# A change to a kernel

A Trainium2 kernel in raw Bass. Each change is traced through the code before it is run; then its result is given, and at the end why.

## The inputs

From the reference program:

~~~python
kernel_name = 'mk_adj_resnorm_d1_adj_r2_cd0312'
_drawn_inputs = setup_inputs
def setup_inputs(seed: int=0):
    np.random.seed(seed)
    _w = jnp.asarray
    def _rec_inputs():
        import jax
        import jax.numpy as jnp
        _gk = jax.random.key(seed)
        x = -0.000929 + 1 * jax.random.normal(jax.random.fold_in(_gk, 1), (2048, 256), jnp.float32)
        _a = jax.random.bernoulli(jax.random.fold_in(_gk, 2), 0.00390625, (2048, 2048))
        _af = _a.astype(jnp.float32)
        _af = _af * jax.random.uniform(jax.random.fold_in(_gk, 3), (2048, 2048), jnp.float32, 0.05, 5.22011)
        adj = _af
        return (x, adj)
    x, adj = _rec_inputs()
    def _L0_gnn_setup():
        import jax, jax.numpy as jnp
        import numpy as np
        N = 1024
        HID = 256
        H = 8
        key = jax.random.key(seed)
        ks = jax.random.split(key, 8)
        x = jax.random.normal(ks[0], (N, HID), dtype=jnp.float32)
        sp = jax.random.normal(ks[1], (N, N), dtype=jnp.float32)
        zero_mask = jax.random.uniform(ks[2], (N, N)) < 0.2
        spatial_encoding = jnp.where(zero_mask, 0.0, sp)
        edge_encoding = jax.random.normal(ks[3], (N, N), dtype=jnp.float32)
        s = 1.0 / np.sqrt(HID)
        Wq = jax.random.normal(ks[4], (HID, HID * H), dtype=jnp.float32) * s
        Wk = jax.random.normal(ks[5], (HID, HID * H), dtype=jnp.float32) * s
        Wv = jax.random.normal(ks[6], (HID, HID * H), dtype=jnp.float32) * s
        Wout = jax.random.normal(ks[7], (HID * H, HID), dtype=jnp.float32) * (1.0 / np.sqrt(HID * H))
        return {'x': x, 'spatial_encoding': spatial_encoding, 'edge_encoding': edge_encoding, 'Wq': Wq, 'Wk': Wk, 'Wv': Wv, 'Wout': Wout}
    _L0_gnn_all = _L0_gnn_setup()
    _L0_gnn_in = {k: v for k, v in _L0_gnn_all.items() if k in ('Wq', 'Wk', 'Wv', 'Wout')}
    del _L0_gnn_all
    return {'x': x, 'adj': adj, 'L0_gnn_Wq': _L0_gnn_in['Wq'], 'L0_gnn_Wk': _L0_gnn_in['Wk'], 'L0_gnn_Wv': _L0_gnn_in['Wv'], 'L0_gnn_Wout': _L0_gnn_in['Wout']}
def setup_inputs(seed=0):
    import zlib
    import numpy as np
    out = dict(_drawn_inputs(seed))
    spreads = {}
    factors = {}
    for name, (base, spread) in spreads.items():
        noise = np.random.default_rng([zlib.crc32(name.encode()), seed]).standard_normal(out[name].shape)
        drawn = base * np.exp(spread * noise) if base else spread * noise
        out[name] = jnp.asarray(drawn.astype(out[name].dtype))
    for name, factor in factors.items():
        out[name] = (out[name] * factor).astype(out[name].dtype)
    return out
~~~

## The kernel

This version passes the check below. Parts that the changes do not touch are left out, as marked.

~~~python
from contextlib import ExitStack
import concourse.bass as bass
from concourse import mybir
F32 = mybir.dt.float32
F32R = mybir.dt.float32r
ALU = mybir.AluOpType
ACT = mybir.ActivationFunctionType
AX_X = mybir.AxisListType.X
P = 128
BANK = 512
HI, LO = 0, 1
BIG = 2.0 ** 100
FLOOR = -1.0e6
NO_FLOOR = -(2.0 ** 120)
LOWEST = -3.0e38
EPS = 1e-5
def columns(w, c, size):
    return w.rearrange("(k p) n -> p k n", p=P)[:, :, bass.ds(c * size, size)]
def graph_attention_layernorm(nc, x, adj, wq, wk, wv, wout, out):
    N, D = x.shape
    H = wq.shape[1] // D
    C = N // (N // H)
    R = N // H
    KC = D // P
    HALVES = R // P
    TILES = C * HALVES
    BANKS = N // BANK
    TPB = BANK // P
    SCALE = float(D) ** -0.5
    assert C == H and KC == 2 and HALVES == 2 and BANKS == 4 and BANK == KC * R
    with ExitStack() as ctx:
        def sem(name):
            return ctx.enter_context(nc.semaphore(name))
        def sbuf(name, shape, dt=F32, where=ctx):
            return where.enter_context(nc.sbuf_tensor(name, shape, dt))
        m_dram = nc.dram_tensor("m_dram", [TILES, P, N], F32, kind="Internal").ap()
# ... lines 37 to 42 left out
        w_split = {n: sbuf(n, [P, 2, KC, D], F32R) for n in ("w_q", "w_k", "w_v")}
        before = ExitStack()
# ... lines 45 to 47 left out
            raw_wout = sbuf("raw_" + what, [P, KC, D], where=before)
            raw_x.append(raw_wout)
        raw_x.pop()
        before.close()
        xt = [sbuf(f"xt{par}", [P, 2, KC, D], F32R) for par in range(2)]
        w_out = sbuf("w_out", [P, 2, KC, D], F32R)
        raw = {n: sbuf("raw_" + n, [P, KC, D]) for n in ("w_q", "w_k", "w_v")}
        m_sb = sbuf("m_sb", [P, BANKS, BANK])
        t_p = sbuf("t_p", [P, N])
        zero_mark = sbuf("zero_mark", [P, BANK], mybir.dt.uint8)
        small = sbuf("small", [P, 160])
        taken = [0]
        def part_of_small(n):
            taken[0] += n
            return small[:, taken[0] - n:taken[0]]
        bank_max = part_of_small(BANKS + 1)
        neg_max, row_sum, floor_exp, denom, rdenom = (part_of_small(1) for _ in range(5))
        chunk_count = part_of_small(BANKS)
        count = part_of_small(TILES)
        no_mask = part_of_small(TILES + 1)
        bn = part_of_small(6)
        mean_var = part_of_small(2 * TILES).rearrange("p (t s) -> p t s", s=2)
        var_eps, std, rstd, newton = (part_of_small(TILES) for _ in range(4))
        bank = [ctx.enter_context(nc.psum_tensor(f"bank{b}", [P, BANK], F32)) for b in range(8)]
        score_bank, pt_bank, y_bank, proj_bank = bank[0:4], bank[4:6], bank[6], bank[7]
        x_loaded, xt_turned, xt_hi, xt_lo = sem("x_loaded"), sem("xt_turned"), sem("xt_hi"), sem("xt_lo")
        wout_loaded, wout_hi, wout_lo = sem("wout_loaded"), sem("wout_hi"), sem("wout_lo")
        y_init = sem("y_init")
        m_loaded = [sem(f"m_loaded{b}") for b in range(BANKS)]
        q_done, k_done, vt_done, v_done = sem("q_done"), sem("k_done"), sem("vt_done"), sem("v_done")
        q_hi, k_hi, vt_hi, v_hi = sem("q_hi"), sem("k_hi"), sem("vt_hi"), sem("v_hi")
        q_lo, k_lo, vt_lo, v_lo = sem("q_lo"), sem("k_lo"), sem("vt_lo"), sem("v_lo")
        scores_done, scored = sem("scores_done"), sem("scored")
        w_hi = {n: sem("hi_" + n) for n in raw}
        w_lo = {n: sem("lo_" + n) for n in raw}
        raw_loaded = {n: sem("loaded_raw_" + n) for n in raw}
        adj_loaded = [sem(f"adj_loaded{i}") for i in range(BANKS)]
        marked, m_chunk, counted, m_stored = sem("marked"), sem("m_chunk"), sem("counted"), sem("m_stored")
        floor_copied, max_ready, exp_done, floor_done = (sem("floor_copied"), sem("max_ready"), sem("exp_done"),
                                                         sem("floor_done"))
        denom_ready, rdenom_ready = sem("denom_ready"), sem("rdenom_ready")
        floors_ready = sem("floors_ready")
        turned, pt_hi, pt_lo = sem("turned"), sem("pt_hi"), sem("pt_lo")
        y_done, y_half, y_added = sem("y_done"), sem("y_half"), sem("y_added")
        adj_rows = adj.rearrange("(f p c) j -> c f p j", f=HALVES, c=C)
        x_tokens = x.rearrange("(f p c) e -> f p c e", f=HALVES, c=C)
        out_tokens = out.rearrange("(f p c) e -> f p c e", f=HALVES, c=C)
        y_tokens = y_acc[:].rearrange("p (c f) e -> p f c e", f=HALVES)
        TERMS = [(a, b, k) for k in range(KC) for a, b in ((HI, HI), (HI, LO), (LO, HI))]
        def project(dst, left, right):
            for o in range(2):
                for i, (a, b, k) in enumerate(TERMS):
                    mm = nc.tensor.matmul(dst[:, o * R:(o + 1) * R], left[:, a, k, o * P:(o + 1) * P],
                                          right[:, b, k, :], start=(i == 0), stop=(i == len(TERMS) - 1))
            return mm
# ... lines 103 to 108 left out
        def turn_x(pe, par, bank_of_x, loads):
            pe.wait_ge(x_loaded, loads)
            for kc in range(KC):
                for f in range(HALVES):
                    mm = nc.tensor.transpose(bank_of_x[:, kc * R + f * P:kc * R + (f + 1) * P],
                                             raw_x[par][:, f, kc * P:(kc + 1) * P], ident[:])
            mm.then_inc(xt_turned, 1)
        def hi_of(act, done, value, dst, src, hi_sem, scale=1.0):
            act.wait_ge(done, value)
            nc.scalar.activation(dst, src, ACT.Copy, scale=scale).then_inc(hi_sem, 1)
        def exp_tile(act, value):
            act.wait_ge(max_ready, value)
            nc.scalar.activation(t_p[:], t_p[:], ACT.Exp, bias=neg_max, scale=1.0,
                                 accum_out=row_sum).then_inc(exp_done, 1)
            nc.scalar.activation(floor_exp, bank_max[:, BANKS:BANKS + 1], ACT.Exp, bias=neg_max,
                                 scale=1.0).then_inc(floor_done, 1)
        def hi_w(act, name, src, loads_sem, loads, used, uses):
            act.wait_ge(loads_sem, loads)
            if uses is not None:
                act.wait_ge(used, uses)
            nc.scalar.activation(w_split[name][:, HI], src, ACT.Copy).then_inc(w_hi[name], 1)
        def hi_wout(act, pieces):
            act.wait_ge(wout_loaded, pieces * 16)
            nc.scalar.activation(w_out[:, HI], raw_wout[:], ACT.Copy).then_inc(wout_hi, 1)
        def lo_w(pool, name, src, value):
            pool.wait_ge(w_hi[name], value)
            nc.gpsimd.tensor_tensor(w_split[name][:, LO], src, w_split[name][:, HI].bitcast(F32),
                                    ALU.subtract).then_inc(w_lo[name], 1)
        def lo_wout(pool, value):
            pool.wait_ge(wout_hi, value)
            nc.gpsimd.tensor_tensor(w_out[:, LO], raw_wout[:], w_out[:, HI].bitcast(F32),
                                    ALU.subtract).then_inc(wout_lo, 1)
        def lo_of(dve, hi_sem, value, dst, hi, src, lo_sem, scale=None):
            dve.wait_ge(hi_sem, value)
            if scale is None:
                ins = nc.vector.tensor_tensor(dst, src, hi.bitcast(F32), ALU.subtract)
            else:
                ins = nc.vector.scalar_tensor_tensor(out=dst, in0=src, scalar=scale, in1=hi.bitcast(F32),
                                                     op0=ALU.mult, op1=ALU.subtract)
            ins.then_inc(lo_sem, 1)
        def score(b, tile):
            if b == 0:
                nc.vector.tensor_scalar(bank_max[:, BANKS:BANKS + 1], no_mask[:, bass.ds(tile, 1)], FLOOR, None,
                                        ALU.add).then_inc(floor_copied, 1)
            nc.vector.tensor_tensor_reduce(out=t_p[:, b * BANK:(b + 1) * BANK], in0=score_bank[b][:],
                                           in1=m_sb[:, b, :], scale=2.0, scalar=LOWEST, op0=ALU.add,
                                           op1=ALU.max, accum_out=bank_max[:, b:b + 1]).then_inc(scored, 1)
        def row_max(dve, value, floors):
            dve.wait_ge(floor_copied, floors)
            dve.wait_ge(scored, value)
            nc.vector.tensor_reduce(neg_max, bank_max, AX_X, ALU.max, negate=True).then_inc(max_ready, 1)
        def m_made(v):
            first = {0: m_sb[:].rearrange("p b k -> p (b k)"), 2: t_p[:]}
            return first.get(v, m_build[:]) if isinstance(v, int) else m_build[:]
        def build_chunk(dve, v, q):
            rows = BANK // C
            s4 = v * BANKS if isinstance(v, int) else dve.snap(v * BANKS)
            dve.wait_ge(adj_loaded[q], v * 16 + 16)
            if not (isinstance(v, int) and v == 0 and q == 0):
                dve.wait_ge(m_chunk, s4 + q if q else s4)
            nc.vector.tensor_scalar(zero_mark[:], adj_chunk[q][:], 0.0, None, ALU.is_equal, ALU.add,
                                    accum_out=chunk_count[:, q:q + 1]).then_inc(marked, 1)
            dve.wait_ge(marked, s4 + (q + 1))
            if q == 0 and isinstance(v, int) and v == 3:
                dve.wait_ge(m_stored, 16 * 2)
            if q == 0 and not (isinstance(v, int) and v <= 3):
                dve.wait_ge(m_stored, v * 16)
            nc.vector.scalar_tensor_tensor(
                out=m_made(v).rearrange("p (c r) -> p c r", c=C)[:, :, q * rows:(q + 1) * rows],
                in0=zero_mark[:].rearrange("p (r c) -> p c r", c=C), scalar=-BIG,
                in1=adj_chunk[q][:].rearrange("p (r c) -> p c r", c=C),
                op0=ALU.mult, op1=ALU.add).then_inc(m_chunk, 1)
            if q == BANKS - 1:
                nc.vector.tensor_reduce(count[:, bass.ds(v, 1)], chunk_count, AX_X, ALU.add).then_inc(counted, 1)
                dve.wait_ge(counted, v + 1)
                nc.vector.tensor_scalar(no_mask[:, bass.ds(v, 1)], count[:, bass.ds(v, 1)], 0.0, NO_FLOOR,
                                        ALU.is_equal, ALU.mult).then_inc(floors_ready, 1)
        def k_part(k_both, part, c):
            return k_both[:, part, :, bass.ds(c * R, R)]
        def v_part(v_both, part, c):
            return v_both[:, bass.ds(c * HALVES, HALVES), part, :]
        def halves(bank_ap):
            return bank_ap[:].rearrange("p (o r) -> p o r", o=2)
        def rows_of(w, h):
            return w[bass.ds(h * R, R), :].rearrange("(a p) e -> p a e", p=P)
        def load_x(sp, par, h):
            sp.dma_start(raw_x[par][:], rows_of(x, h)).then_inc(x_loaded, 16)
        def load_wout(sp, h):
            sp.dma_start(raw_wout[:], rows_of(wout, h)).then_inc(wout_loaded, 16)
        def load_raw(sp, name, c):
            w = {"w_q": wq, "w_k": wk, "w_v": wv}[name]
            sp.dma_start(raw[name][:], columns(w, c, D)).then_inc(raw_loaded[name], 16)
        def load_adj(sp, q, c, f):
            sp.dma_start(adj_chunk[q][:], adj_rows[c, f][:, q * BANK:(q + 1) * BANK]).then_inc(adj_loaded[q], 16)
        def store_m(sp, tile):
            sp.dma_start(m_dram[tile], m_made(tile)).then_inc(m_stored, 16)
        def load_m(sp, b, tile):
            sp.dma_start(m_sb[:, b, :], m_dram[tile][:, b * BANK:(b + 1) * BANK]).then_inc(m_loaded[b], 16)
        early = ExitStack()
        places, adj_chunk = [], []
        def place():
            places.append(sbuf(f"place{len(places)}", [P, KC, D], where=early))
# ... lines 211 to 214 left out
        for _ in range(TILES - BANKS):
# ... lines 216 to 220 left out
        PT_SLOTS = 2
        pt = [sbuf(f"pt_{'hl'[part]}", [P, PT_SLOTS, BANK], F32R) for part in (HI, LO)]
        EARLY_TILES = 4
        early_w = {("w_v", c): places[2 * c] for c in range(C)}
# ... lines 225 to 227 left out
        ident_ready, ident_filled, no_mask_copied = sem("ident_ready"), sem("ident_filled"), sem("no_mask_copied")
        w_src = {"w_k": wk, "w_q": wq, "w_v": wv}
        k_bank, vt_banks, x_banks, v_bank = score_bank[0], pt_bank, score_bank[1:3], proj_bank
        with nc.Block() as block:
            @block.sync
            def _(sp):
                def load_early(name, c):
                    sp.dma_start(early_w[name, c][:], columns(w_src[name], c, D)).then_inc(early_loaded[name, c], 16)
                load_x(sp, 0, 0)
                load_early("w_v", 0)
                load_early("w_k", 0)
                load_wout(sp, 0)
                load_early("w_v", 1)
                for q in range(BANKS // 2):
                    load_adj(sp, q, 0, 0)
                load_early("w_k", 1)
                sp.wait_ge(x_loaded, 16)
                load_x(sp, 1, 1)
                for q in range(BANKS // 2, BANKS):
                    load_adj(sp, q, 0, 0)
                for c in range(2, C):
                    load_early("w_v", c)
                    load_early("w_k", c)
                load_early("w_q", 0)
                load_raw(sp, "w_q", 1)
                load_raw(sp, "w_k", 0)
                load_raw(sp, "w_v", 0)
                for t in range(EARLY_TILES):
                    for q in range(BANKS):
                        sp.wait_ge(m_chunk, t * BANKS + q + 1)
                        load_adj(sp, q, (t + 1) // 2, (t + 1) % 2)
                    if t:
                        sp.wait_ge(m_stored, 16 * t)
                    store_m(sp, t)
                sp.wait_ge(v_done, C)
                load_wout(sp, 1)
                sp.wait_ge(m_stored, 16 * 2)
                for b in range(BANKS):
                    sp.wait_ge(scored, b + 1)
                    load_m(sp, b, 1)
                for f in range(HALVES):
                    sp.dma_start(y_tokens[:, f], x_tokens[f]).then_inc(y_init, 16)
            @block.gpsimd
            def _(pool):
                nc.gpsimd.memset(t_p[:, 0:P], 1.0).then_inc(ident_filled, 1)
                pool.wait_ge(ident_filled, 1)
                nc.gpsimd.affine_select(out=ident[:], in_=t_p[:, 0:P], compare_op=ALU.is_equal, fill=0.0, base=0,
                                        pattern=[[-1, P]], channel_multiplier=1).then_inc(ident_ready, 1)
                lo_w(pool, "w_v", early_w["w_v", 0][:], 1)
                lo_w(pool, "w_k", early_w["w_k", 0][:], 1)
                lo_w(pool, "w_v", early_w["w_v", 1][:], 2)
                lo_wout(pool, 1)
                for c in range(1, C):
                    lo_w(pool, "w_k", early_w["w_k", c][:], c + 1)
                    if c + 1 < C:
                        lo_w(pool, "w_v", early_w["w_v", c + 1][:], c + 2)
                lo_w(pool, "w_q", early_w["w_q", 0][:], 1)
            @block.scalar
            def _(act):
                def hi_early(name, c, used):
                    hi_w(act, name, early_w[name, c][:], early_loaded[name, c], 16, used, c if c else None)
                def hi_x(c):
                    hi_of(act, xt_turned, c + 1, xt[c][:, HI], halves(x_banks[c]), xt_hi)
                hi_x(0)
                hi_early("w_v", 0, vt_done)
                hi_early("w_k", 0, k_done)
                hi_early("w_v", 1, vt_done)
                hi_of(act, vt_done, 1, vt_split[:, HI], halves(vt_banks[0]), vt_hi)
                hi_wout(act, 1)
                for c in range(C):
                    hi_of(act, k_done, c + 1, k_part(k0, HI, c), halves(k_bank), k_hi)
                    if c + 1 < C:
                        hi_early("w_k", c + 1, k_done)
                    if c + 2 < C:
                        hi_early("w_v", c + 2, vt_done)
                    act.wait_ge(v_done, c + 1)
                    if c + 1 < C:
                        hi_of(act, vt_done, c + 2, vt_split[:, HI], halves(vt_banks[(c + 1) % 2]), vt_hi)
                    hi_of(act, v_done, c + 1, v_part(v0, HI, c), halves(v_bank), v_hi)
                    if c == 1:
                        hi_x(1)
                    if c == C - 2:
                        hi_early("w_q", 0, q_done)
                hi_of(act, q_done, 1, q_split[:, HI], halves(y_bank), q_hi, SCALE / 2)
                exp_tile(act, 1)
            @block.vector
            def _(dve):
                def lo_x(c):
                    lo_of(dve, xt_hi, c + 1, xt[c][:, LO], xt[c][:, HI], halves(x_banks[c]), xt_lo)
                lo_x(0)
                lo_of(dve, vt_hi, 1, vt_split[:, LO], vt_split[:, HI], halves(vt_banks[0]), vt_lo)
                for c in range(C):
                    lo_of(dve, k_hi, c + 1, k_part(k0, LO, c), k_part(k0, HI, c), halves(k_bank), k_lo)
                    build_chunk(dve, c // 2, 2 * (c % 2))
                    if c + 1 < C:
                        lo_of(dve, vt_hi, c + 2, vt_split[:, LO], vt_split[:, HI], halves(vt_banks[(c + 1) % 2]), vt_lo)
                    lo_of(dve, v_hi, c + 1, v_part(v0, LO, c), v_part(v0, HI, c), halves(v_bank), v_lo)
                    if c == 1:
                        lo_x(1)
                    if c == C - 1:
                        lo_of(dve, q_hi, 1, q_split[:, LO], q_split[:, HI], halves(y_bank), y_added, SCALE / 2)
                    build_chunk(dve, c // 2, 2 * (c % 2) + 1)
                nc.vector.tensor_copy(no_mask[:, TILES:TILES + 1], no_mask[:, 0:1]).then_inc(no_mask_copied, 1)
                dve.wait_ge(m_stored, 16 * 3)
                for b in range(BANKS):
                    dve.wait_ge(scores_done, b + 1)
                    score(b, 0)
                row_max(dve, BANKS, 1)
            @block.tensor
            def _(pe):
                def early_vt(c):
                    pe.wait_ge(w_lo["w_v"], c + 1)
                    if c >= 2:
                        pe.wait_ge(vt_lo, c - 1)
                    project(vt_banks[c % 2], w_split["w_v"], xt[0]).then_inc(vt_done, 1)
                pe.wait_ge(ident_ready, 1)
                turn_x(pe, 0, x_banks[0], 16)
                pe.wait_ge(xt_lo, 1)
                early_vt(0)
                for c in range(C):
                    pe.wait_ge(w_lo["w_k"], c + 1)
                    if c >= 1:
                        pe.wait_ge(k_lo, c)
                    project(k_bank, w_split["w_k"], xt[0]).then_inc(k_done, 1)
                    if c + 1 < C:
                        early_vt(c + 1)
                    if c == 0:
                        pe.wait_ge(wout_lo, 1)
                    if c == C - 1:
                        pe.wait_ge(w_lo["w_q"], 1)
                        project(y_bank, w_split["w_q"], xt[0]).then_inc(q_done, 1)
                    pe.wait_ge(vt_lo, c + 1)
                    if c >= 1:
                        pe.wait_ge(v_lo, c)
                    project(v_bank, vt_split, w_out).then_inc(v_done, 1)
                    if c == 1:
                        turn_x(pe, 1, x_banks[1], 32)
                pe.wait_ge(k_lo, C)
                pe.wait_ge(xt_lo, 2)
                pe.wait_ge(y_added, 1)
                for b in range(BANKS):
                    scores(k0, 0, b)
# ... lines 370 to 372 left out
        BUILD_BLOCKS = (TILES - EARLY_TILES) // HALVES
        def at(eng, value):
            return value if isinstance(value, int) else eng.snap(value)
        def heads(eng, block_steps, unroll_last=False):
            def one_head(par, h, has_next, more_x):
                block_steps(par, h, 0, has_next, more_x, False)
                with eng.Fori(1, C - 1) as c:
                    block_steps(par, h, c, has_next, more_x, False)
                block_steps(par, h, C - 1, has_next, more_x, False)
            block_steps(0, 0, 0, True, True, True)
            with eng.Fori(1, BUILD_BLOCKS) as c:
                block_steps(0, 0, c, True, True, True)
            for c in range(BUILD_BLOCKS, C):
                block_steps(0, 0, c, True, True, False)
            with eng.Fori(0, (H - 3) // 2) as pair:
                for par in (1, 0):
                    one_head(par, eng.snap(pair * 2 + (2 - par)), True, True)
            one_head(1, H - 3, True, True)
            one_head(0, H - 2, True, False)
            if unroll_last:
                for c in range(C):
                    block_steps(1, H - 1, c, False, False, False)
            else:
                one_head(1, H - 1, False, False)
        def place_of(eng, h, c):
            if isinstance(h, int):
                n = h * C + c if isinstance(c, int) else eng.snap(c + h * C)
            else:
                n = eng.snap(h * C + c)
            return n, isinstance(c, int) and c == 0, isinstance(c, int) and c == C - 1
        with nc.Block() as block:
            @block.sync
            def _(sp):
                def build_loads(c, f, more_adj):
                    v = c * 2 + (EARLY_TILES + f)
                    for q in range(BANKS):
                        sp.wait_ge(m_chunk, v * BANKS + (q + 1))
                        if more_adj or f == 0:
                            load_adj(sp, q, c + (EARLY_TILES // 2 + f), 1 - f)
                    sp.wait_ge(m_stored, v * 16)
                    store_m(sp, v)
                def block_steps(par, h, c, has_next, more_x, builds, more_adj=True):
                    n, opens, closes = place_of(sp, h, c)
                    s4 = at(sp, n * 8)
                    if isinstance(h, int) and h == 0 and isinstance(c, int) and c == C - 2:
                        sp.wait_ge(m_stored, 16 * TILES)
                    for f in range(HALVES):
                        if has_next or not closes:
                            first = at(sp, s4 + (4 * f + 5))
                            for b in range(BANKS):
                                sp.wait_ge(scored, first + b)
                                load_m(sp, b, f if closes else c * 2 + (f + 2))
                        if f == 0:
                            if has_next or not (isinstance(c, int) and c >= C - 2):
                                sp.wait_ge(w_lo["w_q"], n + 2)
                                load_raw(sp, "w_q", (c + 2) % C if isinstance(c, int) else c + 2)
                            if has_next and (more_x or not closes):
                                for name in ("w_k", "w_v"):
                                    sp.wait_ge(w_lo[name], n + (C + 1))
                                    load_raw(sp, name, (c + 1) % C if isinstance(c, int) else c + 1)
                            if more_x and isinstance(c, int) and c == C - 2:
                                sp.wait_ge(q_done, n + 2)
                                load_x(sp, par, h + 2)
                        if builds:
                            build_loads(c, f, more_adj)
                    if more_x and closes:
                        sp.wait_ge(v_done, n + (C + 1))
                        load_wout(sp, h + 2)
                def one_head(par, h, has_next, more_x):
                    with sp.Fori(0, C - 2) as c:
                        block_steps(par, h, c, has_next, more_x, False)
                    for c in range(C - 2, C):
                        block_steps(par, h, c, has_next, more_x, False)
                with sp.Fori(0, BUILD_BLOCKS - 1) as c:
                    block_steps(0, 0, c, True, True, True)
                block_steps(0, 0, BUILD_BLOCKS - 1, True, True, True, more_adj=False)
                for c in range(BUILD_BLOCKS, C):
                    block_steps(0, 0, c, True, True, False)
                with sp.Fori(0, (H - 3) // 2) as pair:
                    for par in (1, 0):
                        one_head(par, sp.snap(pair * 2 + (2 - par)), True, True)
                one_head(1, H - 3, True, True)
                one_head(0, H - 2, True, False)
                one_head(1, H - 1, False, False)
                for c in range(0, C, 2):
                    sp.wait_ge(normed, HALVES * (c + 2))
                    for f in range(HALVES):
                        sp.dma_start(out_tokens[f][:, c:c + 2], y_tokens[:, f, c:c + 2]).then_inc(stored, 16)
                sp.wait_ge(stored, 16 * TILES // 2)
            @block.tensor
            def _(pe):
                def turn(g):
                    for j in range(TPB):
                        mm = nc.tensor.transpose(pt_bank[g % 2][:, j * P:(j + 1) * P],
                                                 t_p[:, (TPB * g + j) * P:(TPB * g + j + 1) * P], ident[:])
                    mm.then_inc(turned, 1)
# ... lines 469 to 480 left out
                def step(par, f, h, n, has_next, more_x, opens, closes):
# ... lines 482 to 485 left out
                    for g in range(BANKS):
# ... lines 487 to 489 left out
                        if has_scores:
                            if g == 0 and f == 1:
                                pe.wait_ge(q_lo, n + 1)
                                if closes:
                                    pe.wait_ge(k_lo, n + (C + 1))
                            pe.wait_ge(scored, s4 + (g + 1))
                            scores(k_split[1 - par if closes and f == 1 else par], 1 - f, g)
                        if g == 1:
                            pe.wait_ge(pt_lo, s4 + 1)
                            pe.wait_ge(y_added, s1 + 1)
                            if f == 0:
                                pe.wait_ge(v_lo, n + C if has_next else H * C)
                            if f == 0 and closes and more_x:
                                turn_x(pe, par, proj_bank, h * 16 + 48)
                            values(par, 0)
                            if has_next and f == 1:
                                pe.wait_ge(w_lo["w_v"], n + (C + 1))
                                pe.wait_ge(k_lo, n + (C + 1))
                                project(proj_bank, w_split["w_v"], xt[1 - par]).then_inc(vt_done, 1)
                        if g == 2:
                            pe.wait_ge(pt_lo, s4 + 2)
                            values(par, 1)
                    if has_q:
                        pe.wait_ge(w_lo["w_q"], n + 2)
                        if closes and more_x:
                            pe.wait_ge(xt_lo, h + 3)
                        if not has_next:
                            pe.wait_ge(q_lo, n)
                        project(proj_bank, w_split["w_q"], xt[1 - par if closes else par]).then_inc(q_done, 1)
                    pe.wait_ge(pt_lo, s4 + 3)
                    values(par, 2)
                    if f == 0:
                        pe.wait_ge(pt_lo, s4 + 4)
                        values(par, 3, range(TPB // 2))
                    if has_next and f == 0:
                        pe.wait_ge(w_lo["w_k"], n + (C + 1))
                        pe.wait_ge(q_lo, n + 1)
                        project(proj_bank, w_split["w_k"], xt[1 - par]).then_inc(k_done, 1)
                    if has_next and f == 1:
                        pe.wait_ge(vt_lo, n + (C + 1))
# ... lines 530 to 532 left out
                    if f == 1:
                        pe.wait_ge(pt_lo, s4 + 4)
                    values(par, 3, range(TPB // 2 if f == 0 else 0, TPB)).then_inc(y_done, 1)
                def block_steps(par, h, c, has_next, more_x, builds):
                    n, opens, closes = place_of(pe, h, c)
                    for f in range(HALVES):
                        step(par, f, h, n, has_next, more_x, opens, closes)
                heads(pe, block_steps)
            @block.gpsimd
            def _(pool):
                def block_steps(par, h, c, has_next, more_x, builds):
                    n, opens, closes = place_of(pool, h, c)
                    if has_next or not closes:
                        lo_w(pool, "w_q", raw["w_q"][:], n + 2)
                    if has_next:
                        lo_w(pool, "w_k", raw["w_k"][:], n + (C + 1))
                        lo_w(pool, "w_v", raw["w_v"][:], n + (C + 1))
                    if has_next and opens:
                        lo_wout(pool, h + 2)
                heads(pool, block_steps)
            @block.scalar
            def _(act):
                def block_steps(par, h, c, has_next, more_x, builds):
                    n, opens, closes = place_of(act, h, c)
                    def hi_next(name, used, uses):
                        hi_w(act, name, raw[name][:], raw_loaded[name], n * 16 + 16, used, uses)
                    for f in range(HALVES):
                        s4 = at(act, n * 8 + 4 * f)
                        for g in range(BANKS):
                            hi_of(act, turned, s4 + (g + 1), pt[HI][:, g % PT_SLOTS, :], pt_bank[g % 2][:], pt_hi)
                            if f == 0:
                                if g == 0 and (has_next or not closes):
                                    hi_next("w_q", q_done, n + 1)
                                if g == 1 and has_next:
                                    hi_next("w_k", k_done, n + C)
                                if g == 2 and has_next:
                                    hi_next("w_v", vt_done, n + C)
                                if g == 1 and closes and more_x:
                                    hi_of(act, xt_turned, h + 3, xt[par][:, HI], halves(proj_bank), xt_hi)
                                if g == 3 and opens and has_next:
                                    hi_wout(act, h + 2)
                            if g == 1 and f == 1 and has_next:
                                hi_of(act, vt_done, n + (C + 1), vt_split[:, HI], halves(proj_bank), vt_hi)
                        if f == 0 and (has_next or not closes):
                            hi_of(act, q_done, n + 2, q_split[:, HI], halves(proj_bank), q_hi, SCALE / 2)
                        if has_next or not (closes and f == 1):
                            exp_tile(act, n * 2 + (f + 2))
                        if has_next and f == 0:
                            hi_of(act, k_done, n + (C + 1), k_part(k_split[1 - par], HI, c), halves(proj_bank), k_hi)
                        if has_next and f == 1:
                            hi_of(act, v_done, n + (C + 1), v_part(v_split[1 - par], HI, c), halves(proj_bank), v_hi)
                heads(act, block_steps)
                act.wait_ge(ln_var, 1)
                nc.scalar.activation(std, var_eps, ACT.Sqrt).then_inc(ln_std, 1)
            @block.vector
            def _(dve):
                def step(par, f, h, n, c, has_next, more_x, builds, opens, closes):
                    s4 = at(dve, n * 8 + 4 * f)
                    s1 = at(dve, n * 2 + f)
                    has_scores = has_next or not (closes and f == 1)
                    for g in range(BANKS):
                        if has_scores:
                            dve.wait_ge(scores_done, s4 + (5 + g))
                            dve.wait_ge(m_loaded[g], s1 * 16 + 16)
                        lo_of(dve, pt_hi, s4 + (g + 1), pt[LO][:, g % PT_SLOTS, :], pt[HI][:, g % PT_SLOTS, :],
                              pt_bank[g % 2][:], pt_lo)
                        if has_scores:
                            score(g, c * HALVES + (f + 1))
                        if g == 0:
                            dve.wait_ge(exp_done, s1 + 1)
                            dve.wait_ge(floor_done, s1 + 1)
                            nc.vector.scalar_tensor_tensor(out=denom, in0=floor_exp,
                                                           scalar=count[:, bass.ds(c * HALVES + f, 1)], in1=row_sum,
                                                           op0=ALU.mult, op1=ALU.add).then_inc(denom_ready, 1)
                            dve.wait_ge(denom_ready, s1 + 1)
                            nc.vector.reciprocal(rdenom, denom).then_inc(rdenom_ready, 1)
                        if builds and g == 2:
                            v = dve.snap(c * HALVES + (f + EARLY_TILES))
                            build_chunk(dve, v, 0)
                        if g == 1 and f == 0 and closes and more_x:
                            lo_of(dve, xt_hi, h + 3, xt[par][:, LO], xt[par][:, HI], halves(proj_bank), xt_lo)
                        if g == 1 and f == 1 and has_next:
                            lo_of(dve, vt_hi, n + (C + 1), vt_split[:, LO], vt_split[:, HI],
                                  halves(proj_bank), vt_lo)
                    if has_scores:
                        row_max(dve, s4 + 8, s1 + 2)
                    if f == 0 and (has_next or not closes):
                        lo_of(dve, q_hi, n + 2, q_split[:, LO], q_split[:, HI], halves(proj_bank), q_lo, SCALE / 2)
                    if builds:
                        build_chunk(dve, v, 1)
                        build_chunk(dve, v, 2)
                    if has_next and f == 0:
                        lo_of(dve, k_hi, n + (C + 1), k_part(k_split[1 - par], LO, c), k_part(k_split[1 - par], HI, c),
                              halves(proj_bank), k_lo)
                    if has_next and f == 1:
                        lo_of(dve, v_hi, n + (C + 1), v_part(v_split[1 - par], LO, c), v_part(v_split[1 - par], HI, c),
                              halves(proj_bank), v_lo)
                    if builds:
                        build_chunk(dve, v, 3)
                    tile = c * HALVES + f
                    y = y_acc[:, tile, :] if isinstance(tile, int) else \
                        y_acc[:, bass.ds(tile, 1), :].rearrange("p a d -> p (a d)")
                    if isinstance(h, int) and h == 0 and opens:
                        dve.wait_ge(y_init, 32)
                    dve.wait_ge(y_done, s1 + 1)
                    dve.wait_ge(rdenom_ready, s1 + 1)
                    nc.vector.scalar_tensor_tensor(out=y, in0=y_bank[:, 0:D], scalar=rdenom, in1=y,
                                                   op0=ALU.mult, op1=ALU.add).then_inc(y_half, 1)
                    dve.wait_ge(y_half, s1 + 1)
                    nc.vector.scalar_tensor_tensor(out=y, in0=y_bank[:, D:2 * D], scalar=rdenom, in1=y,
                                                   op0=ALU.mult, op1=ALU.add).then_inc(y_added, 1)
                    if not has_next:
                        dve.wait_ge(y_added, s1 + 2)
                        nc.vector.bn_stats(bn, y).then_inc(bn_ready, 1)
                        tile = c * HALVES + f
                        dve.wait_ge(bn_ready, tile + 1)
                        nc.vector.bn_aggr(mean_var[:, tile, :], bn).then_inc(mv_ready, 1)
                def block_steps(par, h, c, has_next, more_x, builds):
                    n, opens, closes = place_of(dve, h, c)
                    for f in range(HALVES):
                        step(par, f, h, n, c, has_next, more_x, builds, opens, closes)
                heads(dve, block_steps, unroll_last=True)
                dve.wait_ge(mv_ready, TILES)
                nc.vector.tensor_scalar(var_eps, mean_var[:, :, 1], EPS, None, ALU.add).then_inc(ln_var, 1)
                dve.wait_ge(ln_std, 1)
                nc.vector.reciprocal(rstd, std).then_inc(ln_step, 1)
                dve.wait_ge(ln_step, 1)
                nc.vector.tensor_tensor(newton, rstd, rstd, ALU.mult).then_inc(ln_step, 1)
                dve.wait_ge(ln_step, 2)
                nc.vector.tensor_tensor(std, newton, var_eps, ALU.mult).then_inc(ln_step, 1)
                dve.wait_ge(ln_step, 3)
                nc.vector.tensor_scalar(newton, std, -0.5, 1.5, ALU.mult, ALU.add).then_inc(ln_step, 1)
                dve.wait_ge(ln_step, 4)
                nc.vector.tensor_tensor(var_eps, newton, rstd, ALU.mult).then_inc(ln_step, 1)
                dve.wait_ge(ln_step, 5)
                inv = var_eps
                for t in range(TILES):
                    nc.vector.tensor_scalar(y_acc[:, t, :], y_acc[:, t, :], mean_var[:, t, 0:1], inv[:, t:t + 1],
                                            ALU.subtract, ALU.mult).then_inc(normed, 1)
_INS = ["x", "adj", "L0_gnn_Wq", "L0_gnn_Wk", "L0_gnn_Wv", "L0_gnn_Wout"]
def kernel(**inputs):
# ... lines 674 to 678 left out
    for name in _INS:
        a = _np.ascontiguousarray(inputs[name])
        arrays[f"in_{name}_dram"] = a
        args.append(nc.dram_tensor(f"in_{name}_dram", a.shape, mybir.dt.from_np(a.dtype), kind="ExternalInput").ap())
    args.append(nc.dram_tensor("out_0_dram", inputs["x"].shape, F32, kind="ExternalOutput").ap())
# ... lines 684 to 687 left out
~~~

## The check

Each version is built for the chip and then run in the instruction-level simulator with its race detector on. The run must end, and the outputs must be finite and agree with the reference within bounds. A version can fail by a data race, a semaphore race, a deadlock, NaN or inf, wrong values, a read of memory that it has not written, or a refusal by the build. The simulator fills memory that was never written with NaN and refuses most reads of bytes that still belong to an earlier tile. The race detector takes semaphore waits and drains, with what follows from them, as order. Queue order serves between TensorE's matmuls and transposes, except in the row-tile case below; on another engine it does not order a compute instruction's write after an earlier compute instruction's read, whatever the distance. It also counts as data races, when nothing orders them, two engines on one PSUM bank and 32-partition quadrant, reads included; two matmuls from different row tiles of one tiling mode into one bank and quadrant; and two Pool instructions in which different Q7 cores both read or both write the same 16 partitions, the cores being counted from each operand's start partition. A wait on an engine's compute instruction covers its earlier compute instructions. Most reads of SBUF or PSUM bytes last written under another tensor's name are refused, padding included.

## Change 1, to the kernel above

~~~diff
--- before.py
+++ after.py
@@ -54,20 +54,22 @@
         raw = {n: sbuf("raw_" + n, [P, KC, D]) for n in ("w_q", "w_k", "w_v")}
         m_sb = sbuf("m_sb", [P, BANKS, BANK])
         t_p = sbuf("t_p", [P, N])
-        zero_mark = sbuf("zero_mark", [P, BANK], mybir.dt.uint8)
-        small = sbuf("small", [P, 160])
+        lowered = sbuf("lowered", [P, BANK], mybir.dt.bfloat16)
+        small = sbuf("small", [P, 56])
         taken = [0]
         def part_of_small(n):
             taken[0] += n
             return small[:, taken[0] - n:taken[0]]
         bank_max = part_of_small(BANKS + 1)
         neg_max, row_sum, floor_exp, denom, rdenom = (part_of_small(1) for _ in range(5))
-        chunk_count = part_of_small(BANKS)
+        minus_big = part_of_small(1)
+        chunk_sum = part_of_small(BANKS)
+        lowered_sum = part_of_small(1)
         count = part_of_small(TILES)
         no_mask = part_of_small(TILES + 1)
-        bn = part_of_small(6)
-        mean_var = part_of_small(2 * TILES).rearrange("p (t s) -> p t s", s=2)
-        var_eps, std, rstd, newton = (part_of_small(TILES) for _ in range(4))
+        bn = raw["w_v"][:, 1, 0:6]
+        mean_var = raw["w_v"][:, 0, 0:2 * TILES].rearrange("p (t s) -> p t s", s=2)
+        var_eps, std, rstd, newton = (m_sb[:, 0, i * TILES:(i + 1) * TILES] for i in range(4))
         bank = [ctx.enter_context(nc.psum_tensor(f"bank{b}", [P, BANK], F32)) for b in range(8)]
         score_bank, pt_bank, y_bank, proj_bank = bank[0:4], bank[4:6], bank[6], bank[7]
         x_loaded, xt_turned, xt_hi, xt_lo = sem("x_loaded"), sem("xt_turned"), sem("xt_hi"), sem("xt_lo")
@@ -83,6 +85,7 @@
         raw_loaded = {n: sem("loaded_raw_" + n) for n in raw}
         adj_loaded = [sem(f"adj_loaded{i}") for i in range(BANKS)]
         marked, m_chunk, counted, m_stored = sem("marked"), sem("m_chunk"), sem("counted"), sem("m_stored")
+        summed = sem("summed")
         floor_copied, max_ready, exp_done, floor_done = (sem("floor_copied"), sem("max_ready"), sem("exp_done"),
                                                          sem("floor_done"))
         denom_ready, rdenom_ready = sem("denom_ready"), sem("rdenom_ready")
@@ -130,9 +133,9 @@
         def hi_wout(act, pieces):
             act.wait_ge(wout_loaded, pieces * 16)
             nc.scalar.activation(w_out[:, HI], raw_wout[:], ACT.Copy).then_inc(wout_hi, 1)
-        def lo_w(pool, name, src, value):
-            pool.wait_ge(w_hi[name], value)
-            nc.gpsimd.tensor_tensor(w_split[name][:, LO], src, w_split[name][:, HI].bitcast(F32),
+        def lo_w(eng, name, src, value):
+            eng.wait_ge(w_hi[name], value)
+            eng.tensor_tensor(w_split[name][:, LO], src, w_split[name][:, HI].bitcast(F32),
                                     ALU.subtract).then_inc(w_lo[name], 1)
         def lo_wout(pool, value):
             pool.wait_ge(wout_hi, value)
@@ -160,29 +163,36 @@
         def m_made(v):
             first = {0: m_sb[:].rearrange("p b k -> p (b k)"), 2: t_p[:]}
             return first.get(v, m_build[:]) if isinstance(v, int) else m_build[:]
-        def build_chunk(dve, v, q):
-            rows = BANK // C
+        def mark_chunk(dve, v, q):
             s4 = v * BANKS if isinstance(v, int) else dve.snap(v * BANKS)
             dve.wait_ge(adj_loaded[q], v * 16 + 16)
             if not (isinstance(v, int) and v == 0 and q == 0):
                 dve.wait_ge(m_chunk, s4 + q if q else s4)
-            nc.vector.tensor_scalar(zero_mark[:], adj_chunk[q][:], 0.0, None, ALU.is_equal, ALU.add,
-                                    accum_out=chunk_count[:, q:q + 1]).then_inc(marked, 1)
-            dve.wait_ge(marked, s4 + (q + 1))
+            nc.vector.scalar_tensor_tensor(out=lowered[:], in0=adj_chunk[q][:], scalar=0.0,
+                                           in1=minus_big.to_broadcast([P, BANK]), op0=ALU.is_equal, op1=ALU.mult,
+                                           accum_out=chunk_sum[:, q:q + 1]).then_inc(marked, 1)
+            if q == BANKS - 1:
+                dve.wait_ge(marked, s4 + BANKS)
+                if not (isinstance(v, int) and v == 0):
+                    dve.wait_ge(floors_ready, v)
+                nc.vector.tensor_reduce(lowered_sum, chunk_sum, AX_X, ALU.add).then_inc(summed, 1)
+                dve.wait_ge(summed, v + 1)
+                nc.vector.tensor_scalar(count[:, bass.ds(v, 1)], lowered_sum, -1.0 / BIG, None,
+                                        ALU.mult).then_inc(counted, 1)
+                nc.vector.tensor_scalar(no_mask[:, bass.ds(v, 1)], lowered_sum, 0.0, NO_FLOOR,
+                                        ALU.is_equal, ALU.mult).then_inc(floors_ready, 1)
+        def add_chunk(pool, v, q):
+            rows = BANK // C
+            s4 = v * BANKS if isinstance(v, int) else pool.snap(v * BANKS)
             if q == 0 and isinstance(v, int) and v == 3:
-                dve.wait_ge(m_stored, 16 * 2)
+                pool.wait_ge(m_stored, 16 * 2)
             if q == 0 and not (isinstance(v, int) and v <= 3):
-                dve.wait_ge(m_stored, v * 16)
-            nc.vector.scalar_tensor_tensor(
-                out=m_made(v).rearrange("p (c r) -> p c r", c=C)[:, :, q * rows:(q + 1) * rows],
-                in0=zero_mark[:].rearrange("p (r c) -> p c r", c=C), scalar=-BIG,
-                in1=adj_chunk[q][:].rearrange("p (r c) -> p c r", c=C),
-                op0=ALU.mult, op1=ALU.add).then_inc(m_chunk, 1)
-            if q == BANKS - 1:
-                nc.vector.tensor_reduce(count[:, bass.ds(v, 1)], chunk_count, AX_X, ALU.add).then_inc(counted, 1)
-                dve.wait_ge(counted, v + 1)
-                nc.vector.tensor_scalar(no_mask[:, bass.ds(v, 1)], count[:, bass.ds(v, 1)], 0.0, NO_FLOOR,
-                                        ALU.is_equal, ALU.mult).then_inc(floors_ready, 1)
+                pool.wait_ge(m_stored, v * 16)
+            pool.wait_ge(marked, s4 + (q + 1))
+            nc.gpsimd.tensor_tensor(
+                m_made(v).rearrange("p (c r) -> p c r", c=C)[:, :, q * rows:(q + 1) * rows],
+                lowered[:].rearrange("p (r c) -> p c r", c=C), adj_chunk[q][:].rearrange("p (r c) -> p c r", c=C),
+                ALU.add).then_inc(m_chunk, 1)
         def k_part(k_both, part, c):
             return k_both[:, part, :, bass.ds(c * R, R)]
         def v_part(v_both, part, c):
@@ -273,15 +283,17 @@
                 pool.wait_ge(ident_filled, 1)
                 nc.gpsimd.affine_select(out=ident[:], in_=t_p[:, 0:P], compare_op=ALU.is_equal, fill=0.0, base=0,
                                         pattern=[[-1, P]], channel_multiplier=1).then_inc(ident_ready, 1)
+                nc.gpsimd.memset(minus_big, -BIG).then_inc(ident_filled, 1)
                 lo_w(pool, "w_v", early_w["w_v", 0][:], 1)
-                lo_w(pool, "w_k", early_w["w_k", 0][:], 1)
                 lo_w(pool, "w_v", early_w["w_v", 1][:], 2)
                 lo_wout(pool, 1)
-                for c in range(1, C):
-                    lo_w(pool, "w_k", early_w["w_k", c][:], c + 1)
-                    if c + 1 < C:
-                        lo_w(pool, "w_v", early_w["w_v", c + 1][:], c + 2)
-                lo_w(pool, "w_q", early_w["w_q", 0][:], 1)
+                for c in range(C):
+                    add_chunk(pool, c // 2, 2 * (c % 2))
+                    if c + 2 < C:
+                        lo_w(pool, "w_v", early_w["w_v", c + 2][:], c + 3)
+                    if c == C - 2:
+                        lo_w(pool, "w_q", early_w["w_q", 0][:], 1)
+                    add_chunk(pool, c // 2, 2 * (c % 2) + 1)
             @block.scalar
             def _(act):
                 def hi_early(name, c, used):
@@ -315,18 +327,22 @@
                 def lo_x(c):
                     lo_of(dve, xt_hi, c + 1, xt[c][:, LO], xt[c][:, HI], halves(x_banks[c]), xt_lo)
                 lo_x(0)
+                lo_w(dve, "w_k", early_w["w_k", 0][:], 1)
+                dve.wait_ge(ident_filled, 2)
                 lo_of(dve, vt_hi, 1, vt_split[:, LO], vt_split[:, HI], halves(vt_banks[0]), vt_lo)
                 for c in range(C):
                     lo_of(dve, k_hi, c + 1, k_part(k0, LO, c), k_part(k0, HI, c), halves(k_bank), k_lo)
-                    build_chunk(dve, c // 2, 2 * (c % 2))
+                    mark_chunk(dve, c // 2, 2 * (c % 2))
                     if c + 1 < C:
+                        lo_w(dve, "w_k", early_w["w_k", c + 1][:], c + 2)
                         lo_of(dve, vt_hi, c + 2, vt_split[:, LO], vt_split[:, HI], halves(vt_banks[(c + 1) % 2]), vt_lo)
                     lo_of(dve, v_hi, c + 1, v_part(v0, LO, c), v_part(v0, HI, c), halves(v_bank), v_lo)
                     if c == 1:
                         lo_x(1)
                     if c == C - 1:
                         lo_of(dve, q_hi, 1, q_split[:, LO], q_split[:, HI], halves(y_bank), y_added, SCALE / 2)
-                    build_chunk(dve, c // 2, 2 * (c % 2) + 1)
+                    mark_chunk(dve, c // 2, 2 * (c % 2) + 1)
+                dve.wait_ge(floors_ready, EARLY_TILES)
                 nc.vector.tensor_copy(no_mask[:, TILES:TILES + 1], no_mask[:, 0:1]).then_inc(no_mask_copied, 1)
                 dve.wait_ge(m_stored, 16 * 3)
                 for b in range(BANKS):
@@ -542,13 +558,25 @@
             def _(pool):
                 def block_steps(par, h, c, has_next, more_x, builds):
                     n, opens, closes = place_of(pool, h, c)
+                    v = at(pool, c * HALVES + EARLY_TILES) if builds else None
                     if has_next or not closes:
                         lo_w(pool, "w_q", raw["w_q"][:], n + 2)
                     if has_next:
                         lo_w(pool, "w_k", raw["w_k"][:], n + (C + 1))
+                    if builds:
+                        add_chunk(pool, v, 0)
+                    if has_next:
                         lo_w(pool, "w_v", raw["w_v"][:], n + (C + 1))
+                    if builds:
+                        add_chunk(pool, v, 1)
                     if has_next and opens:
                         lo_wout(pool, h + 2)
+                    if builds:
+                        for q in range(2, BANKS):
+                            add_chunk(pool, v, q)
+                        v = at(pool, c * HALVES + (1 + EARLY_TILES))
+                        for q in range(BANKS):
+                            add_chunk(pool, v, q)
                 heads(pool, block_steps)
             @block.scalar
             def _(act):
@@ -590,6 +618,7 @@
                     s4 = at(dve, n * 8 + 4 * f)
                     s1 = at(dve, n * 2 + f)
                     has_scores = has_next or not (closes and f == 1)
+                    v = at(dve, c * HALVES + (f + EARLY_TILES)) if builds else None
                     for g in range(BANKS):
                         if has_scores:
                             dve.wait_ge(scores_done, s4 + (5 + g))
@@ -606,9 +635,8 @@
                                                            op0=ALU.mult, op1=ALU.add).then_inc(denom_ready, 1)
                             dve.wait_ge(denom_ready, s1 + 1)
                             nc.vector.reciprocal(rdenom, denom).then_inc(rdenom_ready, 1)
-                        if builds and g == 2:
-                            v = dve.snap(c * HALVES + (f + EARLY_TILES))
-                            build_chunk(dve, v, 0)
+                        if builds and g in (1, 2):
+                            mark_chunk(dve, v, g - 1)
                         if g == 1 and f == 0 and closes and more_x:
                             lo_of(dve, xt_hi, h + 3, xt[par][:, LO], xt[par][:, HI], halves(proj_bank), xt_lo)
                         if g == 1 and f == 1 and has_next:
@@ -619,8 +647,7 @@
                     if f == 0 and (has_next or not closes):
                         lo_of(dve, q_hi, n + 2, q_split[:, LO], q_split[:, HI], halves(proj_bank), q_lo, SCALE / 2)
                     if builds:
-                        build_chunk(dve, v, 1)
-                        build_chunk(dve, v, 2)
+                        mark_chunk(dve, v, 2)
                     if has_next and f == 0:
                         lo_of(dve, k_hi, n + (C + 1), k_part(k_split[1 - par], LO, c), k_part(k_split[1 - par], HI, c),
                               halves(proj_bank), k_lo)
@@ -628,7 +655,7 @@
                         lo_of(dve, v_hi, n + (C + 1), v_part(v_split[1 - par], LO, c), v_part(v_split[1 - par], HI, c),
                               halves(proj_bank), v_lo)
                     if builds:
-                        build_chunk(dve, v, 3)
+                        mark_chunk(dve, v, 3)
                     tile = c * HALVES + f
                     y = y_acc[:, tile, :] if isinstance(tile, int) else \
                         y_acc[:, bass.ds(tile, 1), :].rearrange("p a d -> p (a d)")
~~~

### Trace

1. The diff, in order.
   - `zero_mark` (uint8, 512 B) becomes `lowered` (bf16, 1024 B). `small` goes from 160 to 56 columns.
   - `minus_big`, `chunk_sum` and `lowered_sum` are new parts of `small`. `bn` and `mean_var` move into `raw["w_v"]`; `var_eps, std, rstd, newton` move into `m_sb[:, 0, 0:64]`. Semaphore `summed` is new.
   - `lo_w` takes its engine. `build_chunk` splits into `mark_chunk` (VectorE) and `add_chunk` (Pool).
   - Block one: Pool fills `minus_big`, VectorE takes `lo_w` for `w_k`, and the marks and adds are distributed. `floors_ready` is awaited before the `no_mask` copy.
   - Block two: Pool gets eight adds per build block, and the marks sit at g=1, g=2 and twice after the g loop.

2. Sizes. C=8, TILES=16, BANKS=4. `part_of_small` takes 5+5+1+4+1+16+17 = 49 columns of 56. Growth is 512 B for `lowered` minus 416 B for `small`, so 96 B. The allocations of `k_split`, `v_split`, `y_acc` and others are left out, so no total can be formed. One more semaphore stays below the 256 on the core, of which some are reserved.

3. Are the values the same? For a zero in adj, `is_equal` gives 1 and the product is -2^100, exact in bf16. Otherwise the product is -0.0. Pool then forms -2^100+0 or adj-0, as before. `chunk_sum` holds -2^100 times a count up to 512, and `lowered_sum` a count up to 2048; both are exact in fp32. `-1.0 / BIG` is -2^-100, a normal number, so `count` is exact. A sum of -0.0 still equals 0.0. This rests on the accumulator being a sum, which the use as `row_sum` on another engine does not prove; nothing printed contradicts it.

4. Operand legality. `add_chunk` has shape [128, 8, 64] on all three operands, all in SBUF at partition 0, with bf16 and fp32 inputs and fp32 output. GpSimd may not touch PSUM, by the Trainium skill's PSUM page, and no PSUM operand appears. `mark_chunk` reads fp32 and a broadcast [P,1], both from partition 0, so the two inputs start in one quadrant.

5. Who writes `minus_big` before VectorE reads it? Pool's second memset raises `ident_filled` to 2, and `dve.wait_ge(ident_filled, 2)` precedes the first mark. The earlier Pool wait for 1 cannot be met by the second increment, which is issued after that wait.

6. `lowered` handoff. At v=0, q=0 there is no wait and no earlier user. At v=0, q=1 VectorE waits `m_chunk` 1, which is add(0,0). At v=9, q=0 it waits 36, which is add(8,3). At v=15, q=3 it waits 63. Pool waits `marked` s4+q+1: 1, 37 and 64. The buffer alternates strictly. Pool's read of `adj_chunk` has no `adj_loaded` wait of its own, but the mark waited for it and `marked` carries it. The refill waits `m_chunk` v*4+q+1, after both readers.

7. Could `chunk_sum[0]` of tile v+1 overwrite what the reduce of v is reading? VectorE order alone would not cover this. `dve.wait_ge(summed, v + 1)` inside q=3 does. `lowered_sum` has two readers, and its next write waits `floors_ready` v, incremented by the later reader, covering the earlier. The final `no_mask` copy waits `floors_ready` 4.
   - In block two, the score of tile t runs at step t-1. By then tile t+2's q=3 mark has awaited `floors_ready` t+2. For the late tiles, waits such as `y_half` on later VectorE instructions cover tile 15.

8. Does Pool's add(2,0) into `t_p` overtake its own `affine_select`, which reads `t_p[:, 0:P]`? Pool has no direct wait on `ident_ready`. PE waits it, then `xt_turned`, `xt_hi` and VectorE's `lo_x(0)` precede every mark, and Pool waits `marked` 9. The chain closes it.

9. Other destinations. `m_sb` (v=0) is read by `score(b, 0)` after VectorE waited `m_chunk` 15. `t_p` (v=2) is rewritten by scores after `m_stored` 48. `m_build` for v=3 waits `m_stored` 32, so store 1 is finished. From v=4 Pool waits v*16, so all earlier stores are finished. `m_build`'s own allocation is left out.

10. Moved scratch. `bn` first writes `raw["w_v"]` in head 7. Its last Pool read is the 64th `lo_w`; PE waits that before its projection, ACT follows through `vt_hi`, and VectorE waits `vt_hi` 64. No later load exists, since head 6 skips it when closing. A rewrite of `bn` follows a `y_added` wait later than the previous `bn_aggr`.
    - `m_sb[:, 0]`: loads per bank number 1+126 = 127, and VectorE's last wait is 126*16+16 = 127*16. The last score precedes `mv_ready` 16. ACT's reads and writes are bracketed by `ln_var` and `ln_std`. All reads are under the written names.

11. `lo_w` for `w_k` on VectorE. It waits `w_hi` c+1, and ACT waited `k_done` c, so PE is finished with the old LO half. `w_lo["w_k"]` changes incrementer from VectorE (8 times) to Pool at 9. That Pool instruction waits `w_hi` 9, behind `k_done` 8, before which PE awaited `w_lo` 8. The increments are ordered.

12. Does block one deadlock?
    - c=0: VectorE's `lo_w` k0 needs only ACT. mark(0,0) needs `k_hi` 1. `lo_w` k1 needs `w_hi` 2, after `k_done` 1. mark(0,1) needs add(0,0).
    - Pool's `lo_w` v2 needs `vt_done` 2, which needs `w_lo` v of 2, issued before the loop.
    - c=3: `lo_w` v5 needs `vt_done` 5, served by the value 5 made at c=2.
    - c=6: `lo_w` w_q needs ACT after `v_done` 7 and `vt_done` 8; the eighth v split was made at c=5. add(3,0) needs store 1, whose waits end at `m_chunk` 8. No cycle.

13. Does block two deadlock? At f=0 mark(4,1) needs add(4,0), behind `lo_w` w_q and w_k; ACT gives those by g=1. mark(4,2) needs `lo_w` w_v, from ACT at g=2. mark(4,3) needs add(4,2), behind `lo_wout`, from ACT at g=3 of f=0. None lies behind a later mark on the printed lines; PE's turn waits are partly left out (step). SP stores tile 4 after `m_chunk` 20, which add(5,0) awaits through `m_stored` 80. Trip c=3 (v=10, 11) has the same pattern. The last, c=5, adds v=14 and 15, ending at `m_chunk` 64, and SP's final build block expects 64.

14. No fault is found. The riskiest new access is Pool's write into `t_p` after its own read, closed by `pool.wait_ge(marked, s4 + (q + 1))` through the transpose chain. The remaining doubt is 96 more bytes in a total that cannot be formed, and the builder's view of the new operands. The forecast is a pass.

Verdict before the run: it passes the check (chance of passing: 82 in 100).

### Result

The version passed the check.

## Why change 1 passed

A near version deadlocked:

~~~text
DeadlockException: Deadlock detected!
simulate(): machine quiescent with 59 timeline(s) still parked — deadlock:
  core 0 I-10758: parked on SemWait { wait: SyncWait { sync_type: semaphore, id: 129, ant_name: Some("lo_w_q"), wait_mode: sem_ge_reg, wait_value: None, wait_reg: Some("SP_tmp_915") }, receive_overhead_ns: 0 }
  core 0 I-2073: parked on SemWait { wait: SyncWait { sync_type: semaphore, id: 129, ant_name: Some("lo_w_q"), wait_mode: sem_ge_imm, wait_value: Some(2), wait_reg: None }, receive_overhead_ns: 29 }
~~~

From that version to this one:

~~~diff
--- before.py
+++ after.py
@@ -559,16 +559,20 @@
                 def block_steps(par, h, c, has_next, more_x, builds):
                     n, opens, closes = place_of(pool, h, c)
-                    if builds:
-                        v = at(pool, c * HALVES + EARLY_TILES)
-                        for q in range(BANKS):
-                            add_chunk(pool, v, q)
+                    v = at(pool, c * HALVES + EARLY_TILES) if builds else None
                     if has_next or not closes:
                         lo_w(pool, "w_q", raw["w_q"][:], n + 2)
                     if has_next:
                         lo_w(pool, "w_k", raw["w_k"][:], n + (C + 1))
+                    if builds:
+                        add_chunk(pool, v, 0)
+                    if has_next:
                         lo_w(pool, "w_v", raw["w_v"][:], n + (C + 1))
+                    if builds:
+                        add_chunk(pool, v, 1)
                     if has_next and opens:
                         lo_wout(pool, h + 2)
                     if builds:
+                        for q in range(2, BANKS):
+                            add_chunk(pool, v, q)
                         v = at(pool, c * HALVES + (1 + EARLY_TILES))
                         for q in range(BANKS):
~~~

The place most easily broken is Pool's order in a build block. `mark_chunk(dve, v, 2)` stands after VectorE's `q_lo` step. That step waits `q_hi` n+2. ACT gives it only after `q_done` n+2, and TensorE projects q only after `pe.wait_ge(w_lo["w_q"], n + 2)`. So Pool's `lo_w(pool, "w_q", raw["w_q"][:], n + 2)` must come before the add that waits for mark 2.

The near version issued all four adds first. At n=0, v=4, `add_chunk(pool, v, 2)` waits `marked` 19. VectorE cannot reach that mark, because the w_q split that frees it is queued behind the same add. The message shows two waits on `lo_w_q`. The one with immediate 2 is likely TensorE's, and the one on `SP_tmp_915` likely SP's `sp.wait_ge(w_lo["w_q"], n + 2)`.

This version issues the w_q and w_k splits, then add 0, the w_v split, add 1, `lo_wout`, and only then adds 2 and 3. Marks 0 and 1 sit inside the g loop at `g in (1, 2)`, before the q step, so adds 0 and 1 need no new projection. The deciding rule comes from the code: one engine's stream stops at an unmet wait, and a cycle through such waits never ends.

The trace in hindsight. The forecast was right. Step 13 decided it by placing the Pool splits against the marks. It left out the link that matters most: mark 2 follows the `q_lo` step and so needs the w_q split.

Step 12 is terse but true in "served by the value 5 made at c=2". `early_vt(4)` raises `vt_done` to 5, and TensorE issues it in trip c=3. It needs the `w_lo["w_v"]` value 5 that Pool issues at c=2, which is the value the step means, so there is no cycle.

Step 13 rested partly on left-out lines of step, and step 2 on left-out allocations. The pass settles the space and the acceptance of the new operands. The chip was not run.

To carry over. When work moves to another engine's queue, check for each wait placed there whether its producer stands behind a result that the same queue issues later; here the w_q split had to precede the add that waits for mark 2.
